# A change to a kernel

A Trainium2 kernel in raw Bass. Each change is traced through the code before it is run; then its result is given, and at the end why.

## The inputs

From the reference program:

~~~python
kernel_name = 'mk_decoder_postln_d1_seqx_r8_6158b8'
~~~

The reference program's inputs, by name, type and shape:

~~~text
x: float32 [32, 64, 128]
ctx_1024: float32 [32, 64, 128]
L0_attn_in_proj_w: float32 [384, 128]
L0_attn_in_proj_b: float32 [384]
L0_attn_out_proj_w: float32 [128, 128]
L0_attn_out_proj_b: float32 [128]
L0_xattn_Wq: float32 [128, 128]
L0_xattn_bq: float32 [128]
L0_xattn_Wk: float32 [128, 128]
L0_xattn_bk: float32 [128]
L0_xattn_Wv: float32 [128, 128]
L0_xattn_bv: float32 [128]
L0_xattn_Wo: float32 [128, 128]
L0_xattn_bo: float32 [128]
L0_ffn_sW1: float32 [1, 128, 512]
L0_ffn_sb1: float32 [1, 512]
L0_ffn_sW2: float32 [1, 512, 128]
L0_ffn_sb2: float32 [1, 128]
L0_ffn_rW1: float32 [15, 128, 256]
L0_ffn_rb1: float32 [15, 256]
L0_ffn_rW2: float32 [15, 256, 128]
L0_ffn_rb2: float32 [15, 128]
L0_ffn_gW: float32 [128, 15]
L0_ffn_gb: float32 [15]
~~~

## The kernel

This version passes the check below. Parts that the changes do not touch are left out, as marked.

~~~python
from contextlib import ExitStack
import concourse.bass as bass
from concourse import mybir
F32 = mybir.dt.float32
I32 = mybir.dt.int32
BF16 = mybir.dt.bfloat16
ALU = mybir.AluOpType
ACT = mybir.ActivationFunctionType
AX_X = mybir.AxisListType.X
P = 128
E = 128
S, B = 32, 64
T = S * B
NG = T // P
NC = 4
# ... lines 16 to 19 left out
EPS = 1e-5
W_Q, W_K, W_V, W_O, X_Q, X_K, X_V, X_O = (i * E for i in range(8))
C_ID = 0
# ... lines 23 to 32 left out
NE = 15
FE = 256
NX = NE + 2
TOPK = 3
EW = FE + 2 * E + 2
ROOM = T + P
NT = (TOPK * T + NE * (P - 1)) // P
# ... lines 40 to 61 stand in the diff
        def sem(name):
            return ctx.enter_context(nc.semaphore(name))
        psum = ctx.enter_context(nc.psum_tensor("psum", [P, 8 * 512], F32))
        bank = [psum[:, 512 * i:512 * i + 512] for i in range(8)]
# ... lines 66 to 98 left out
        expert_w = sb("expert_w", [P, NX, EW])
# ... lines 100 to 117 stand in the diff
        run_over = sb("run_over", [P, RUNS + 2])
# ... lines 119 to 128 stand in the diff
        probs_turned = turned_room[:, 0:1024].rearrange("p (a b) -> p a b", a=2)
        head_out = turned_room[:, 1024:1024 + 2 * P].rearrange("p (a b) -> p a b", a=2)
        q_heads_room = q_heads[:, :, :, :].rearrange("p a b c -> p (a b c)")
        k_heads_room = k_heads[:, :, :, :].rearrange("p a b c -> p (a b c)")
        v_blocks_room = v_blocks[:, :, :].rearrange("p b e -> p (b e)")
        x2_pre = x1_pre
        bn3 = probs[:, 2, 0:NG * 6].rearrange("p (g a) -> p g a", g=NG)
        mean_var3 = probs[:, 2, NG * 6:NG * 8].rearrange("p (g a) -> p g a", g=NG)
        rstd3 = probs[:, 2, NG * 8:NG * 9]
        nmean3 = probs[:, 2, NG * 9:NG * 10]
        var_eps3 = probs[:, 2, NG * 10:NG * 11]
        newton3 = probs[:, 2, NG * 11:NG * 12]
        selected = probs[:, 0, 0:4 * TOPK * NE].rearrange("p (a b) -> p a b", b=NE)
        one_hot = probs[:, 0, 256:256 + 4 * TOPK * NE].rearrange("p (g k e) -> p g k e", g=4, k=TOPK)
        gates = probs[:, 1, 0:NG * (NE + 1)].rearrange("p (g e) -> p g e", g=NG)
        ctx_room = expert_w[:, 0:6, 0:512]
        ctx_row, kT, v_turned = ctx_room[:, 0:2, :], ctx_room[:, 2:4, :], ctx_room[:, 4:6, :]
        x1T_room = xT
        x1T_out = x1T_room.rearrange("p (o l c t n) -> p c n l t o", o=OCT, l=4, c=NC, t=16, n=2)
        q_heads2 = q_heads_room.rearrange("p (a b h) -> p a b h", a=2, h=4)
        probs2 = k_heads_room[:, 0:3072].rearrange("p (a b) -> p a b", a=3)
# ... lines 150 to 160 stand in the diff
        b2_blocks = v_pairs_room[:, 0:8 * E].rearrange("p (h a) -> p h a", h=2)
        routed_y = [q_heads_room[:, 0:2048].rearrange("p (g e) -> p g e", e=E),
# ... lines 163 to 166 left out
        h_shared = [xT[:, :].rearrange("p (a b c) -> p a b c", a=2, b=2),
# ... lines 168 to 175 stand in the diff
        o += 4 * P
        y_tile = k_heads_room[:, o:o + NB * E].rearrange("p (a b) -> p a b", a=NB)
        ident = consts[:, C_ID:C_ID + P]
# ... lines 179 to 213 left out
        s_head_psum = sem("s_head_psum")
# ... lines 215 to 221 left out
        s_small = sem("s_small")
        s_b2 = sem("s_b2")
        s_router_ready = sem("s_router_ready")
# ... lines 225 to 230 left out
        s_chosen = sem("s_chosen")
# ... lines 232 to 242 stand in the diff
        s_landed = sem("s_landed")
        s_x_tile = [sem(f"s_x_tile{k}") for k in range(NB)]
        s_tile_turned = sem("s_tile_turned")
        s_x_tileT = sem("s_x_tileT")
        s_staged = sem("s_staged")
# ... lines 248 to 259 stand in the diff
        s_gatesT = sem("s_gatesT")
        s_acc = sem("s_acc")
# ... lines 262 to 264 left out
        s_ln3 = sem("s_ln3")
        s_rstd3 = sem("s_rstd3")
        s_final = sem("s_final")
        s_final_v = sem("s_final_v")
# ... lines 269 to 301 left out
        s_x2 = sem("s_x2")
        block = ctx.enter_context(nc.Block(no_gpsimd_drain=True))
        SP = mybir.EngineType.SP
        SCALE1 = float(D) ** -0.5
        SCALE2 = float(E) ** -0.5
        CTX_EARLY = 5
# ... lines 308 to 324 stand in the diff
            return stage[:, t % NS, :]
        def shared_bank(k, a):
            return bank[2 * (k % 2) + a]
        def store(queue, c, i):
            dst = out.rearrange("(j c n) (h b) e -> c (n h) b j e", j=PAIRS, c=NC, h=2)[c, i, :, :, :]
            queue.dma_start(dst, acc[:, 4 * c + i, :]).then_inc(s_out, 16)
        @block.sync
        def _(sp):
# ... lines 333 to 357 left out
            sp.dma_start(x_rows[:, :, :], x_n).then_inc(s_x_rows, 16)
# ... lines 359 to 362 left out
            v_by_batch(2)
# ... lines 364 to 370 stand in the diff
            for c in range(NC):
# ... lines 372 to 376 left out
            for c in range(NC):
                for h in range(2):
                    sp.dma_start(x1[:, 4 * c + h:4 * c + 4:2, :],
                                 x1_scr.rearrange("(h q x) e -> h q x e", h=2, q=P)[h][:, 2 * c:2 * c + 2, :]
                                 ).then_inc(s_x1_loaded[c], 16)
            sp.wait_ge(s_k_heads2, OCT)
            sp.wait_ge(s_v_pairs, OCT)
# ... lines 384 to 449 stand in the diff
        def _(pe):
# ... lines 451 to 677 left out
            def shared_out(c, j):
                if j == 0:
# ... lines 680 to 683 left out
                    if c == 1:
                        pe.wait_ge(s_acc, 1)
# ... lines 686 to 692 stand in the diff
# ... lines 693 to 882 left out
            def tile_turned(t):
# ... lines 884 to 890 stand in the diff
# ... lines 891 to 896 left out
            def tile_out(t):
                pe.wait_ge(s_h_tile, t + 1)
                if t >= 2:
                    pe.wait_ge(s_y_tile, t - 1)
                for a in range(2):
                    mm = pe.matmul(bank[6 + t % 2][:, 0:E], h_tile[:, t % 2, a, :],
# ... lines 903 to 909 stand in the diff
                    tile_turned(i)
                if 1 <= i < NT + 1:
                    tile_in(i - 1)
                if i == 2:
                    pe.wait_ge(s_acc, 2)
# ... lines 915 to 920 left out
        def _(act):
# ... lines 922 to 939 left out
            def k_masked(c):
# ... lines 941 to 943 left out
                for h in range(4):
                    a = act.activation(k_heads[:, c % 2, h, :], bank[1][:, :], ACT.Identity, bias=bias_k_masked[:, h:h + 1],
                                       scale=m_h4[:, h:h + 1])
                a.then_inc(s_k_heads, 1)
            def exps(g):
                act.wait_ge(s_shifted, g + 1)
                if g >= 3:
                    act.wait_ge(s_probs_turned, g - 2)
                act.activation(probs[:, g % 3, :], bank[2 + g % 2][:, :], ACT.Exp, scale=SCALE1).then_inc(s_exps, 1)
            def u_out(g):
                act.wait_ge(s_head_psum, g + 1)
# ... lines 955 to 1024 left out
            def x2T_out(c):
                act.wait_ge(s_x2_turned, c + 1)
                act.copy(x2T[:, 512 * c:512 * c + 512], bank[CHAIN_BANK[c]]).then_inc(s_x2T, 1)
            def x2_apply(c):
                act.wait_ge(s_nmean2, c + 1)
                for j in range(4):
                    act.activation(x2[:, 4 * c + j, :], x2_pre[:, c % 2, j, :], ACT.Identity, bias=nmean2[:, c % 2, j:j + 1],
                                   scale=rstd2[:, c % 2, j:j + 1]).then_inc(s_x2, 1)
# ... lines 1033 to 1042 stand in the diff
                    act.wait_ge(s_cross_proj, c - 1)
                act.copy(o_rowsT[:, c % 2, :], bank[CHAIN_BANK[c]]).then_inc(s_o_rowsT, 1)
            def gates_out(h):
                act.wait_ge(s_gates_turned, h + 1)
                act.copy(gatesT[:, h, :], bank[7][:, P * h:P * h + P]).then_inc(s_gatesT, 1)
# ... lines 1048 to 1084 left out
            u_out(5)
            exps(9)
            exps(10)
            k_masked(3)
            exps(11)
            u_out(6)
            u_out(7)
            exps(12)
# ... lines 1093 to 1105 left out
            u_out(15)
            x1T_by_octet(2)
            x1T_by_octet(3)
            k_masked2(2)
            q_masked_first(slice(0, 2))
            q_masked_first(slice(2, 8))
            v_apart(2)
            exps2(0)
# ... lines 1114 to 1130 left out
            x2_apply(0)
# ... lines 1132 to 1138 stand in the diff
            exp_logits(0)
# ... lines 1140 to 1155 left out
            exps2(15)
# ... lines 1157 to 1163 stand in the diff
            u2_out(15)
# ... lines 1165 to 1167 left out
            shared_gelu(1)
# ... lines 1169 to 1177 stand in the diff
            shared_gelu(4)
# ... lines 1179 to 1182 left out
            def applied3(first, count, half):
                act.wait_ge(s_nmean3, half)
                for g in range(first, first + count):
# ... lines 1186 to 1192 stand in the diff
                    t = i
# ... lines 1194 to 1196 left out
                    for a in range(2):
                        ins = act.activation(h_tile[:, t % 2, a, :], bank[2 + t % 2][:, P * a:P * a + P], ACT.Gelu,
                                             bias=tile_weights(t)[:, EW - 2 + a:EW - 1 + a])
                    ins.then_inc(s_h_tile, 1)
                if i >= 1:
# ... lines 1202 to 1217 stand in the diff
            dve.memset(ones[:, :], 1.0).then_inc(s_ones, 1)
# ... lines 1219 to 1221 left out
            dve.tensor_tensor(bias_k_masked[:, :], m_h4, bias_cols[:, 1:2].broadcast_to([P, 4]), ALU.mult).then_inc(s_prep, 1)
            dve.memset(mean_var2[:, :, :, 2:3], EPS)
            dve.memset(more_sum[:, 0, :], 0.0)
            dve.memset(totals[:, 1, :], 1.0)
            dve.memset(run_over[:, 0:1], 1.0)
# ... lines 1227 to 1233 stand in the diff
                dve.wait_ge(s_first_proj, 2)
                for h in range(4):
                    ins = dve.tensor_scalar(k_heads[:, 0, h, 0:P], bank[5][:, 0:P], m_h4[:, h:h + 1], bias_k_masked[:, h:h + 1],
                                            ALU.mult, ALU.add)
                ins.then_inc(s_k_start, 1)
# ... lines 1239 to 1390 left out
            def routed(ins):
                step[0] += 1
                ins.then_inc(s_routed, 1)
                dve.wait_ge(s_routed, step[0])
            def route_top(c):
# ... lines 1396 to 1416 left out
                dve.tensor_tensor(route_exp[:, :, :], route_in[:, :, 0:NE + TOPK],
                                  route_in[:, :, NE:NE + 1].broadcast_to([P, 4, NE + TOPK]), ALU.subtract).then_inc(s_logits_shifted, 1)
            def route_slots(c):
                dve.wait_ge(s_ranks, c + 1)
                dve.tensor_tensor(selected[:, :, :].rearrange("p (g k) e -> p g k e", k=TOPK), one_hot[:, :, :, :],
                                  bank[CHAIN_BANK[c]][:, 0:64].rearrange("p (g e) -> p g e", e=16)[:, :, 0:NE]
                                  .unsqueeze(2).broadcast_to([P, 4, TOPK, NE]), ALU.mult).then_inc(s_selected, 1)
                dve.wait_ge(s_selected, c + 1)
                with nc.allow_low_precision(reason="whole numbers below 2**24"):
# ... lines 1426 to 1449 stand in the diff
                                         in0=x2[:, 4 * c:4 * c + 4, :], scalar=2.0,
                                         in1=bank[SHARED_BANK[c]].rearrange("p (g e) -> p g e", e=E),
                                         op0=ALU.mult, op1=ALU.add).then_inc(s_acc, 1)
# ... lines 1453 to 1597 left out
# ... lines 1598 to 1609 stand in the diff
            flat = totals[:, 2:NL, :].rearrange("p c e -> p (c e)")
            routed(dve.tensor_tensor(by_level, flat.unsqueeze(2).broadcast_to([P, NC * NE, NJ]),
# ... lines 1612 to 1614 left out
            for c in range(NL):
                ins = dve.tensor_tensor(by_expert[:, c, :, :], totals[:, c, :].unsqueeze(1).broadcast_to([P, NE, NE]),
# ... lines 1617 to 1626 stand in the diff
            routed(dve.tensor_tensor(totals[:, :, :], totals[:, :, :], run_end[:, :, :], ALU.subtract))
# ... lines 1628 to 1631 left out
            routed(dve.tensor_tensor(run_data[:, :, :], run_data[:, :, :],
                                     run_over[:, 0:RUNS + 1].unsqueeze(1).broadcast_to([P, 2, RUNS + 1]), ALU.mult))
# ... lines 1634 to 1640 stand in the diff
            def expert_staged(t, expert_of):
                if t % 4 == 0:
                    expert_of = nc.values_load_multi_w_load_instructions(
                        tile_of(t, 1), engines=[mybir.EngineType.DVE], min_val=0, max_val=NE,
                        skip_runtime_bounds_check_because="the table counts the experts that end before the tile")[1]
                if t >= NS:
                    dve.wait_ge(s_tile_out, t - NS + 1)
# ... lines 1648 to 1659 stand in the diff
                    dve.wait_ge(s_tile_psum, t - 1)
# ... lines 1661 to 1686 stand in the diff
                    ins = dve.bn_stats(bn3[:, 4 * c + j, :], acc[:, 4 * c + j, :])
                ins.then_inc(s_y_sum, 1)
                dve.wait_ge(s_y_sum, 4 * c + TOPK + 1)
                for j in range(4):
                    ins = dve.bn_aggr(mean_var3[:, 4 * c + j, :], bn3[:, 4 * c + j, :])
# ... lines 1692 to 1700 stand in the diff
                routed(dve.tensor_scalar(rstd3[:, gs].bitcast(I32), var_eps3[:, gs].bitcast(I32), 1, None, ALU.logical_shift_right))
                routed(dve.tensor_scalar(rstd3[:, gs].bitcast(I32), rstd3[:, gs].bitcast(I32), -1.0, float(0x5f3759df),
                                         ALU.mult, ALU.add))
            def root_newton(c0, c1):
                gs = slice(4 * c0, 4 * c1)
                routed(dve.scalar_tensor_tensor(out=newton3[:, gs], in0=var_eps3[:, gs], scalar=-0.5, in1=rstd3[:, gs],
                                                op0=ALU.mult, op1=ALU.mult))
                routed(dve.tensor_tensor(newton3[:, gs], newton3[:, gs], rstd3[:, gs], ALU.mult))
                routed(dve.scalar_tensor_tensor(out=rstd3[:, gs], in0=newton3[:, gs], scalar=1.5, in1=rstd3[:, gs],
                                                op0=ALU.add, op1=ALU.mult))
            def sum_mean(c0, c1):
                gs = slice(4 * c0, 4 * c1)
                dve.scalar_tensor_tensor(out=nmean3[:, gs], in0=mean_var3[:, gs, 0], scalar=-1.0,
                                         in1=rstd3[:, gs], op0=ALU.mult, op1=ALU.mult).then_inc(s_nmean3, 1)
            def sum_applied(first, count, root):
                dve.wait_ge(s_nmean3, root)
                for g in range(first, first + count):
                    dve.tensor_scalar(acc[:, g, :], acc[:, g, :], rstd3[:, g:g + 1], nmean3[:, g:g + 1],
                                      ALU.mult, ALU.add).then_inc(s_final_v, 1)
# ... lines 1720 to 1723 left out
            for t in range(NT):
                xinT_out(t)
                if t == 3:
# ... lines 1727 to 1759 stand in the diff
            sum_applied(4 * (NC - 1), 2, 3)
        @block.gpsimd
        def _(pool):
            pool.memset(v_blocks[:, B // 4:B, :].rearrange("p b e -> p (b e)"), 0.0).then_inc(s_v_zero, 1)
            pool.memset(minus_half[:, :], -0.5)
            def x_biased(c):
                if c == 0:
                    pool.wait_ge(s_x_rows, 16)
                    pool.wait_ge(s_bias_rows, 16)
                pool.tensor_tensor(x_rows[:, 4 * c:4 * c + 4, :], x_rows[:, 4 * c:4 * c + 4, :],
                                   bias_rows[:, R_BO:R_BO + E].unsqueeze(1).broadcast_to([P, 4, E]), ALU.add).then_inc(s_x_biased, 1)
            def normalise(g):
                pool.wait_ge(s_inv_sums, 2 * (g + 1))
                pool.tensor_tensor(probs[:, g % 3, :].rearrange("p (a t) -> p a t", t=S),
                                   probs[:, g % 3, :].rearrange("p (a t) -> p a t", t=S),
                                   inv_sums[:, g % 2, :].unsqueeze(2).broadcast_to([P, 16, S]), ALU.mult).then_inc(s_probs, 1)
# ... lines 1776 to 1785 left out
            def x1_biased(c):
                pool.wait_ge(s_x1_loaded[c], 32)
                pool.tensor_tensor(x1[:, 4 * c:4 * c + 4, :], x1[:, 4 * c:4 * c + 4, :],
                                   bias_rows[:, R_XO:R_XO + E].unsqueeze(1).broadcast_to([P, 4, E]), ALU.add).then_inc(s_x1_biased, 1)
# ... lines 1790 to 1792 left out
            def scatter(first, count):
                for n in range(first, first + count):
# ... lines 1795 to 1806 stand in the diff
# ... lines 1807 to 1854 left out
# ... lines 1855 to 1870 stand in the diff
        return np.asarray(inputs[name])
# ... lines 1872 to 1891 left out
        axis=1).astype(np.float32)
# ... lines 1893 to 1905 left out
    a["g_b"] = f("L0_ffn_gb")
# ... lines 1907 to 1914 stand in the diff
# ... lines 1915 to 1924 left out
~~~

## The check

Each version is built for the chip and then run in the instruction-level simulator with its race detector on. The run must end, and the outputs must be finite and agree with the reference within bounds. A version can fail by a data race, a semaphore race, a deadlock, NaN or inf, wrong values, a read of memory that it has not written, or a refusal by the build. The simulator fills memory that was never written with NaN and refuses most reads of bytes that still belong to an earlier tile.

## Change 1, to the kernel above

~~~diff
--- before.py
+++ after.py
@@ -40,22 +40,21 @@
 TABLE = NT + -NT % 4
 NL = NC + 2
 RUNS = NL * NE
-DONE_BY = tuple((4 * P * TOPK * (c + 1) + NE * (P - 1)) // P for c in range(NC))
 SOON = (NC - 1) * 4 * TOPK
 NB = 8
+NY = 4
 NS = 5
-XW = E + 2
-ROWS = NE * ROOM + P
+ROWS = NE * ROOM + TABLE * P
 K_IOTA, K_BASE, K_T, K_TP, K_J = 0, NE, 2 * NE, 2 * NE + TABLE, 2 * NE + 2 * TABLE
 K_L = K_J + T // P
 K_FIRST = K_L + NE * NE
 K_RUN = K_FIRST + NE
 K_END = K_RUN + RUNS + 1
-def build(nc, x_t, x_n, ctx_k, ctx_v, w_pack, c_pack, b_row, e_w, e_b2, g_w, g_b, k_row, dst_rows, out):
+def build(nc, x_t, x_n, ctx_k, ctx_v, w_pack, c_pack, b_row, e_w, e_b2, g_w, g_b, k_row, out):
     v_scr = nc.dram_tensor("v_scr", [T, E], F32).ap()
     x1_scr = nc.dram_tensor("x1_scr", [T, E], F32).ap()
-    x_srt = nc.dram_tensor("x_srt", [ROWS, XW], F32).ap()
-    y_tok = nc.dram_tensor("y_tok", [NT * P + TOPK * T, E], F32).ap()
+    x_srt = nc.dram_tensor("x_srt", [ROWS, E], F32).ap()
+    y_srt = nc.dram_tensor("y_srt", [ROWS, E], F32).ap()
     with ExitStack() as ctx:
         def sb(name, shape, dt=F32):
             return ctx.enter_context(nc.sbuf_tensor(name, shape, dt))
@@ -100,18 +99,15 @@
         router_w = sb("router_w", [P, NE])
         router_b = sb("router_b", [P, NE])
         row_consts = sb("row_consts", [P, K_END])
-        result_rows = sb("result_rows", [P, NG * TOPK + TABLE], I32)
         tri = sb("tri", [P, P], BF16)
         ones = sb("ones", [P, P], BF16)
-        pad = sb("pad", [P, XW])
+        gate_cols = sb("gate_cols", [P, NG, TOPK])
         route_in = sb("route_in", [P, 4, NE + 8])
         route_exp = sb("route_exp", [P, 4, NE + TOPK])
         chosen = sb("chosen", [P, NG, NE], BF16)
         chosen_sum = sb("chosen_sum", [P, NE])
         carry = sb("carry", [P, NC + 1, NE], BF16)
-        y_rows = sb("y_rows", [P, TABLE], I32)
         slot = sb("slot", [P, NG * TOPK], mybir.dt.uint32)
-        ends = sb("ends", [P, NE], I32)
         totals = sb("totals", [P, NL, NE])
         more_sum = sb("more_sum", [P, NL + 1, NE])
         run_end = sb("run_end", [P, NL, NE])
@@ -119,10 +115,10 @@
         run_data = sb("run_data", [P, 2, RUNS + 1])
         tile_data = sb("tile_data", [P, 32])
         t_data = sb("t_data", [P, 32], I32)
-        used_f = sb("used_f", [1, TABLE])
-        done_count = sb("done_count", [1, 2])
+        late_f = sb("late_f", [1, NB])
+        used_f = sb("used_f", [1, NC, TABLE])
         t_late = sb("t_late", [1, NB], I32)
-        t_landed = sb("t_landed", [1, 2, NB], I32)
+        t_landed = sb("t_landed", [1, NC, NY], I32)
         logit_sum = sb("logit_sum", [P, NG])
         top_experts = sb("top_experts", [P, 4, 8], mybir.dt.uint32)
         x1 = x_rows
@@ -150,11 +146,10 @@
         o_rowsT = k_heads_room[:, 3072:4096].rearrange("p (a b) -> p a b", a=2)
         out_cols = turned_room[:, :].rearrange("p (a b) -> p a b", a=2)
         out_rows = v_rows[:, :, :].rearrange("p g e -> p (g e)").rearrange("p (a b) -> p a b", a=2)
-        o = NG * TOPK * XW
+        o = NG * TOPK * P
         q_row = v_blocks_room[:, o:o + 512]
         qT = v_blocks_room[:, o + 512:o + 1536].rearrange("p (a b) -> p a b", a=2)
-        payloads = v_blocks_room[:, 0:NG * TOPK * XW].rearrange("p (g k e) -> p g k e", g=NG, k=TOPK)
-        x2 = payloads[:, :, 0, 0:E]
+        x2 = v_blocks_room[:, 0:NG * E].rearrange("p (g e) -> p g e", g=NG)
         acc = x_rows
         ctx_kv_room = k_heads2[:, :, :, :].rearrange("p a o m -> p (a o m)")
         v_pairs_room = v_pairs[:, :, :, :, :].rearrange("p g a b c -> p (g a b c)")
@@ -168,8 +163,8 @@
                     turned_room[:, :].rearrange("p (a b c) -> p a b c", a=2, b=2)]
         table_room = k_heads_room[:, 0:RUNS * NE]
         stage = ctx_kv_room[:, 0:NS * EW].rearrange("p (a b) -> p a b", a=NS)
-        x_tile = k_heads_room[:, 0:NB * XW].rearrange("p (a b) -> p a b", a=NB)
-        o = NB * XW
+        x_tile = k_heads_room[:, 0:NB * E].rearrange("p (a b) -> p a b", a=NB)
+        o = NB * E
         x_tileT = k_heads_room[:, o:o + 2 * P].rearrange("p (a b) -> p a b", a=2)
         o += 2 * P
         h_tile = k_heads_room[:, o:o + 4 * P].rearrange("p (a f b) -> p a f b", a=2, f=2)
@@ -232,11 +227,8 @@
         s_ranks = sem("s_ranks")
         s_slots = sem("s_slots")
         s_selected = sem("s_selected")
-        s_payload_gates = sem("s_payload_gates")
-        s_payloads = sem("s_payloads")
         s_scattered = sem("s_scattered")
         s_ends = sem("s_ends")
-        s_filled = sem("s_filled")
         s_late_rows = sem("s_late_rows")
         s_late = sem("s_late")
         s_tables = sem("s_tables")
@@ -248,12 +240,11 @@
         s_tile_psum = sem("s_tile_psum")
         s_h_tile = sem("s_h_tile")
         s_tile_out = sem("s_tile_out")
-        s_y_rows = sem("s_y_rows")
         s_y_tile = sem("s_y_tile")
-        s_y_scattered = [sem(f"s_y_scattered{k}") for k in range(NB)]
-        s_y_loaded = [sem(f"s_y_loaded{c}") for c in range(NC - 1)]
+        s_y_stored = [sem(f"s_y_stored{k}") for k in range(NY)]
+        s_y_got = [sem(f"s_y_got{c}") for c in range(NC - 1)]
         s_y_sum = sem("s_y_sum")
-        s_y_last = [sem(f"s_y_last{k}") for k in range(TOPK)]
+        s_y_last = [sem(f"s_y_last{j}") for j in range(4)]
         s_nmean3 = sem("s_nmean3")
         s_gates = sem("s_gates")
         s_gates_turned = sem("s_gates_turned")
@@ -308,17 +299,9 @@
         LAST_BANK = (7, 1, 2, 3)
         NORM_V = 14
         CHAIN_BANK = (5, 4, 5, 4)
-        RELOAD_LAG = 9
-        RELOAD_LAST = 57
-        SUMS_AT = (39, 48, 57)
-        ROOTS_AT = 52
+        SUMS_AT = (42, 57)
         SHARED_TILES = (8, 14, 20, 26)
         SHARED_BANK = (6, 6, 5, 4)
-        def reload_y(queue, c):
-            for k in range(TOPK):
-                queue.dma_start(routed_y[k][:, 4 * c:4 * c + 4, :],
-                                y_tok[NT * P:NT * P + TOPK * T, :].rearrange("(k p g) e -> k p g e", g=NG, p=P)[k][:, 4 * c:4 * c + 4, :]
-                                ).then_inc(s_y_loaded[c] if c < NC - 1 else s_y_last[k], 16)
         def tile_of(m, what):
             return t_data[m // 32 * 32 + what:m // 32 * 32 + what + 1, m % 32:m % 32 + 4]
         def tile_weights(t):
@@ -364,7 +347,6 @@
             v_by_batch(3)
             ctx_loaded(1, 0)
             ctx_loaded(1, 1)
-            sp.dma_start(result_rows[:, :], dst_rows).then_inc(s_small, 16)
             sp.dma_start(router_w[:, :], g_w).then_inc(s_small, 16)
             sp.dma_start(router_b[:, :], g_b.partition_broadcast(P)).then_inc(s_small, 16)
             sp.dma_start(row_consts[:, :], k_row.partition_broadcast(P)).then_inc(s_small, 16)
@@ -384,66 +366,44 @@
             sp.dma_start(expert_w[:, :, :], e_w.rearrange("x p f -> p x f")).then_inc(s_expert_w, 16)
             sp.wait_ge(s_out_psum, NP)
             sp.dma_start(b2_blocks, e_b2.rearrange("p (h a) -> p h a", h=2)).then_inc(s_b2, 16)
-            sp.wait_ge(s_router_ready, 5)
-            sp.dma_start(x_srt[NE * ROOM:ROWS, :], pad[:, :]).then_inc(s_filled, 16)
-            sp.wait_ge(s_ends, 1)
-            for e in range(0, NE, 4):
-                k = min(4, NE - e)
-                ends_of = nc.values_load_multi_w_load_instructions(
-                    ends[0:1, e:e + k], engines=[SP], min_val=0, max_val=NE * ROOM - P,
-                    skip_runtime_bounds_check_because="an expert has room for every token")[1]
-                for j in range(k):
-                    sp.dma_start(x_srt[bass.ds(ends_of[j], P), :], pad[:, :]).then_inc(s_filled, 16)
-            def landed_by(n, least):
-                return [sp.value_load(t_landed[0:1, n, k:k + 1], min_val=16 * (least // NB), max_val=16 * (TABLE // NB))
-                        for k in range(NB)]
             late_rows = 16 * (1 + TOPK * NG - SOON)
             sp.wait_ge(s_late, 1)
-            rows_of = [sp.value_load(t_late[0:1, k:k + 1], min_val=16, max_val=late_rows) for k in range(NB)]
+            rows_of = [sp.value_load(t_late[0:1, k:k + 1], min_val=16, max_val=late_rows) for k in (3, 7)]
             sp.wait_ge(s_tables, 1)
-            sp.wait_ge(s_filled, 16 * (NE + 1))
             sp.wait_ge(s_scattered, 16 * (SOON - 1))
+            def row_of(t):
+                return nc.values_load_multi_w_load_instructions(
+                    tile_of(t, 0), engines=[SP], min_val=0, max_val=NE * ROOM + P * (TABLE - 1),
+                    skip_runtime_bounds_check_because="the table ends at the last tile's row")[1]
+            def x_loaded(t, rows):
+                sp.dma_start(x_tile[:, t % NB, :], x_srt[bass.ds(rows[t // 4][t % 4], P), :]).then_inc(s_x_tile[t % NB], 16)
+            def y_stored(t, rows):
+                sp.wait_ge(s_y_tile, t + 1)
+                if t >= NY:
+                    sp.wait_ge(s_y_stored[t % NY], 16 * (t // NY))
+                sp.dma_start(y_srt[bass.ds(rows[t // 4][t % 4], P), :], y_tile[:, t % NB, :]).then_inc(s_y_stored[t % NY], 16)
+            rows = {}
+            for t in range(NB):
+                if t % 4 == 0:
+                    rows[t // 4] = row_of(t)
+                    sp.wait_ge(s_late_rows, rows_of[t // 4])
+                x_loaded(t, rows)
+            sp.wait_ge(s_late_rows, late_rows)
             for t in range(NT):
-                if t % 4 == 0:
-                    row_of = nc.values_load_multi_w_load_instructions(
-                        tile_of(t, 0), engines=[SP], min_val=0, max_val=NE * ROOM,
-                        skip_runtime_bounds_check_because="the table ends at the last tile's row")[1]
-                if t < NB:
-                    sp.wait_ge(s_late_rows, rows_of[t])
-                else:
-                    if t == NB:
-                        sp.wait_ge(s_late_rows, late_rows)
-                    sp.wait_ge(s_y_tile, t - NB + 1)
-                    sp.wait_ge(s_y_rows, (t - NB) // 4 + 1)
-                sp.dma_start(x_tile[:, t % NB, :], x_srt[bass.ds(row_of[t % 4], P), :]).then_inc(s_x_tile[t % NB], 16)
-                if t == NB - 1:
-                    sp.wait_ge(s_landed, 1)
-                    landed = landed_by(0, NE)
-                if t == 2 * NB:
-                    landed_all = landed_by(1, TOPK * T // P)
-                for c in range(NC - 2):
-                    if t == DONE_BY[c] + RELOAD_LAG:
-                        for k in range(NB):
-                            sp.wait_ge(s_y_scattered[k], 16 * -(-(DONE_BY[c] - k) // NB))
-                        reload_y(sp, c)
-                if t == RELOAD_LAST:
-                    for k in range(NB):
-                        sp.wait_ge(s_y_scattered[k], landed[k])
-                    reload_y(sp, NC - 2)
-            for g in range(4):
+                if t + NB < NT:
+                    if t % 4 == 0:
+                        rows[(t + NB) // 4] = row_of(t + NB)
+                    sp.wait_ge(s_tile_turned, t + 1)
+                    x_loaded(t + NB, rows)
+                y_stored(t, rows)
+                if t % 4 == 3:
+                    del rows[t // 4]
+            for c in range(NC - 1):
+                for g in range(4):
+                    sp.wait_ge(s_final, 4 * c + g + 1)
+                    store(sp, c, g)
+            for g in range(2):
                 sp.wait_ge(s_final_v, g + 1)
-                store(sp, 0, g)
-            for k in range(NB):
-                sp.wait_ge(s_y_scattered[k], landed_all[k])
-            reload_y(sp, NC - 1)
-            for g in range(4):
-                sp.wait_ge(s_final, g + 1)
-                store(sp, 1, g)
-            for g in range(4):
-                sp.wait_ge(s_final, 5 + g)
-                store(sp, NC - 2, g)
-            for g in range(2):
-                sp.wait_ge(s_final_v, 5 + g)
                 store(sp, NC - 1, g)
             sp.wait_ge(s_out, 16 * NC * PAIRS)
         @block.tensor
@@ -686,7 +646,7 @@
                     if c == 2:
                         pe.wait_ge(s_selected, NC - 1)
                     if c == NC - 1:
-                        pe.wait_ge(s_ends, 2)
+                        pe.wait_ge(s_ends, 1)
                     pe.matmul(bank[SHARED_BANK[c]][:, :], gatesT[:, c // 2, :], b2_blocks[:, c % 2, :], start=True, stop=False,
                               skip_group_check=True)
                 o = bank[SHARED_BANK[c]][:, E * j:E * j + E]
@@ -884,7 +844,7 @@
                 pe.wait_ge(s_x_tile[t % NB], 16 * (t // NB + 1))
                 if t >= 2:
                     pe.wait_ge(s_x_tileT, t - 1)
-                pe.transpose(bank[t % 2][:, 0:P], x_tile[:, t % NB, 0:E], ident).then_inc(s_tile_turned, 1)
+                pe.transpose(bank[t % 2][:, 0:P], x_tile[:, t % NB, :], ident).then_inc(s_tile_turned, 1)
             def tile_in(t):
                 pe.wait_ge(s_x_tileT, t + 1)
                 pe.wait_ge(s_staged, t + 1)
@@ -903,7 +863,7 @@
                                    tile_weights(t)[:, FE + E * a:FE + E * a + E], start=(a == 0), stop=(a == 1))
                 mm.then_inc(s_tile_out, 1)
             pe.wait_ge(s_h_shared, 4 * NC)
-            pe.wait_ge(s_ends, 2)
+            pe.wait_ge(s_ends, 1)
             pe.wait_ge(s_slots, NC)
             for i in range(NT + 2):
                 if i < NT:
@@ -1033,10 +993,6 @@
             def exp_logits(c):
                 act.wait_ge(s_logits_shifted, 2 * c + 2)
                 act.activation(route_exp[:, :, :], route_exp[:, :, :], ACT.Exp).then_inc(s_logit_exps, 1)
-            def payload(c):
-                act.wait_ge(s_x2, 4 * c + 4)
-                for k in range(1, TOPK):
-                    act.copy(payloads[:, 4 * c:4 * c + 4, k, 0:E], x2[:, 4 * c:4 * c + 4, :]).then_inc(s_payloads, 1)
             def orT_out(c):
                 act.wait_ge(s_o_turned, c + 1)
                 if c >= 2:
@@ -1132,7 +1088,6 @@
             u2_out(4)
             x2T_out(0)
             exps2(8)
-            payload(0)
             q_masked2(3, range(0, 2))
             u2_out(5)
             u2_out(6)
@@ -1157,7 +1112,6 @@
             u2_out(12)
             orT_out(2)
             u2_out(13)
-            payload(1)
             exp_logits(1)
             shared_gelu(0)
             u2_out(14)
@@ -1169,9 +1123,7 @@
             x2_apply(3)
             gates_out(0)
             exp_logits(2)
-            payload(2)
             x2T_out(3)
-            payload(3)
             exp_logits(3)
             shared_gelu(2)
             shared_gelu(3)
@@ -1186,7 +1138,7 @@
                     act.activation(acc[:, g, :], acc[:, g, :], ACT.Identity, bias=nmean3[:, g:g + 1],
                                    scale=rstd3[:, g:g + 1]).then_inc(s_final, 1)
             def root3():
-                act.wait_ge(s_ln3, 2 * NC + 1)
+                act.wait_ge(s_ln3, 2 * NC)
                 act.activation(rstd3[:, 4 * (NC - 1):NG], rstd3[:, 4 * (NC - 1):NG], ACT.Sqrt).then_inc(s_rstd3, 1)
             for i in range(NT + 1):
                 if i < NT:
@@ -1202,16 +1154,14 @@
                     t = i - 1
                     act.wait_ge(s_tile_out, t + 1)
                     if t >= NB:
-                        act.wait_ge(s_y_scattered[t % NB], 16 * (t // NB))
-                    act.activation(y_tile[:, t % NB, :], bank[6 + t % 2][:, 0:E], ACT.Copy,
-                                   scale=x_tile[:, t % NB, E:E + 1]).then_inc(s_y_tile, 1)
-                if i in (ROOTS_AT + 4, ROOTS_AT + 5):
-                    applied3(4 + 2 * (i - ROOTS_AT - 4), 2, 1)
+                        act.wait_ge(s_y_stored[t % NY], 16 * ((t - NB) // NY + 1))
+                    act.copy(y_tile[:, t % NB, :], bank[6 + t % 2][:, 0:E]).then_inc(s_y_tile, 1)
+            applied3(0, 4 * (NC - 2), 1)
             applied3(4 * (NC - 2), 4, 2)
             root3()
             applied3(NG - 2, 2, 3)
             for g in range(2):
-                act.wait_ge(s_final, 9 + g)
+                act.wait_ge(s_final, 4 * (NC - 1) + 1 + g)
                 store(act, NC - 1, 2 + g)
         @block.vector
         def _(dve):
@@ -1227,7 +1177,6 @@
             dve.memset(run_over[:, RUNS + 1:RUNS + 2], 0.0)
             dve.memset(run_data[:, 0, RUNS:RUNS + 1], float(NE * ROOM))
             dve.memset(tile_data[:, :], 0.0)
-            dve.memset(pad[:, :], 0.0).then_inc(s_router_ready, 1)
             dve.tensor_copy(tri[:, :], consts[:, C_TRI:C_TRI + P]).then_inc(s_router_ready, 1)
             def k_masked_first():
                 dve.wait_ge(s_prep, 2)
@@ -1426,24 +1375,20 @@
                     dve.tensor_reduce(slot[:, 12 * c:12 * c + 12], selected[:, :, :], AX_X, ALU.add).then_inc(s_slots, 1)
             def route_gates(c):
                 lsc = logit_sum[:, 4 * c:4 * c + 4]
-                gate = payloads[:, 4 * c:4 * c + 4, :, E]
+                gate = gate_cols[:, 4 * c:4 * c + 4, :]
                 dve.wait_ge(s_logit_exps, c + 1)
                 routed(dve.tensor_reduce(lsc, route_exp[:, :, 0:NE], AX_X, ALU.add))
                 routed(dve.reciprocal(lsc, lsc))
-                dve.tensor_tensor(gate, route_exp[:, :, NE:NE + TOPK], lsc.unsqueeze(2).broadcast_to([P, 4, TOPK]),
-                                  ALU.mult).then_inc(s_payload_gates, 1)
+                dve.tensor_tensor(gate, route_exp[:, :, NE:NE + TOPK], lsc.unsqueeze(2).broadcast_to([P, 4, TOPK]), ALU.mult)
                 routed(dve.tensor_tensor(route_in[:, :, 0:NE], route_exp[:, :, 0:NE], lsc.unsqueeze(2).broadcast_to([P, 4, NE]), ALU.mult))
                 dve.tensor_tensor(gates[:, 4 * c:4 * c + 4, 0:NE], route_in[:, :, 0:NE], chosen[:, 4 * c:4 * c + 4, :],
                                   ALU.mult).then_inc(s_gates, 1)
             def router_ready():
                 dve.memset(gates[:, :, NE:NE + 1], 1.0).then_inc(s_router_ready, 1)
-                dve.wait_ge(s_small, 64)
+                dve.wait_ge(s_small, 48)
                 dve.tensor_copy(run_data[:, 1, :], row_consts[:, K_RUN:K_END])
                 dve.tensor_scalar(carry[:, 0, :], row_consts[:, K_BASE:K_BASE + NE], 1.0 / P, None, ALU.mult).then_inc(s_router_ready, 1)
-                dve.wait_ge(s_head_psum, NG)
-                dve.tensor_copy(payloads[:, :, :, E + 1].bitcast(I32),
-                                result_rows[:, 0:NG * TOPK].rearrange("p (g k) -> p g k", k=TOPK)).then_inc(s_router_ready, 1)
-                dve.wait_ge(s_router_ready, 5)
+                dve.wait_ge(s_router_ready, 3)
             def shared_result(c):
                 dve.wait_ge(s_shared_out, c + 1)
                 dve.scalar_tensor_tensor(out=acc[:, 4 * c:4 * c + 4, :],
@@ -1598,12 +1543,11 @@
             route_slots(3)
             count_bank = bank[CHAIN_BANK[3]]
             so_far = count_bank[:, 64:64 + NC * NE].rearrange("p (c e) -> p c e", c=NC)
-            dve.tensor_copy(ends[:, :], so_far[:, NC - 1, :]).then_inc(s_ends, 1)
             dve.tensor_tensor(totals[:, 0, :], so_far[:, NC - 2, :], row_consts[:, K_FIRST:K_FIRST + NE], ALU.is_ge)
             dve.tensor_tensor(totals[:, 2:NL, :], so_far, row_consts[:, K_BASE:K_BASE + NE].unsqueeze(1).broadcast_to([P, NC, NE]),
                               ALU.subtract).then_inc(s_ends, 1)
             shared_result(0)
-            dve.wait_ge(s_ends, 2)
+            dve.wait_ge(s_ends, 1)
             NJ = T // P - 1
             by_level = table_room[:, 0:NC * NE * NJ].rearrange("p (r j) -> p r j", j=NJ)
             by_expert = table_room.rearrange("p (c e j) -> p c e j", c=NL, j=NE)
@@ -1617,10 +1561,10 @@
                                         row_consts[:, K_L:K_FIRST].rearrange("p (e j) -> p e j", j=NE), ALU.mult)
             routed(ins)
             routed(dve.tensor_reduce(more_sum[:, 1:NL + 1, :], by_expert, AX_X, ALU.add))
-            dve.tensor_scalar(used_f[:, 0:NB], row_consts[0:1, K_T:K_T + NB], more_sum[0:1, 1, NE - 1:NE],
+            dve.tensor_scalar(late_f[:, :], row_consts[0:1, K_T:K_T + NB], more_sum[0:1, 1, NE - 1:NE],
                               float(16 * (TOPK * NG - SOON)), ALU.is_ge, ALU.mult)
             routed(dve.tensor_tensor(run_end[:, :, :], more_sum[:, 1:NL + 1, :], more_sum[:, 0:NL, :], ALU.subtract))
-            dve.tensor_scalar(t_late[:, :], used_f[:, 0:NB], 16.0, None, ALU.add).then_inc(s_late, 1)
+            dve.tensor_scalar(t_late[:, :], late_f[:, :], 16.0, None, ALU.add).then_inc(s_late, 1)
             routed(dve.tensor_tensor(run_end[:, :, :], run_end[:, :, :],
                                      more_sum[:, 0:NL, NE - 1:NE].broadcast_to([P, NL, NE]), ALU.add))
             dve.tensor_scalar(run_over[:, 1:RUNS + 1], run_end[:, :, :].rearrange("p c e -> p (c e)"), place, None, ALU.is_le)
@@ -1634,7 +1578,6 @@
             routed(dve.tensor_reduce(tile_data[:, 0:2], run_data[:, :, :], AX_X, ALU.add))
             routed(dve.scalar_tensor_tensor(out=tile_data[:, 0:1], in0=place, scalar=float(P), in1=tile_data[:, 0:1],
                                             op0=ALU.mult, op1=ALU.add))
-            routed(dve.tensor_scalar(tile_data[:, 0:1], tile_data[:, 0:1], float(NE * ROOM), None, ALU.min))
             routed(dve.transpose(run_data[0:64, 0, 0:32], tile_data[0:64, :]))
             dve.tensor_copy(t_data[0:64, :], run_data[0:64, 0, 0:32]).then_inc(s_tables, 1)
             dve.wait_ge(s_tables, 1)
@@ -1648,12 +1591,6 @@
                 dve.tensor_copy(stage[:, t % NS, :],
                                 expert_w[:, bass.ds(expert_of[t % 4], 1), :].rearrange("p a b -> p (a b)")).then_inc(s_staged, 1)
                 return expert_of
-            def tile_rows(first):
-                n = min(4, NT - first)
-                for t in range(first, first + n):
-                    dve.wait_ge(s_x_tile[t % NB], 16 * (t // NB + 1))
-                dve.tensor_tensor(y_rows[:, first:first + n], x_tile[:, first % NB:first % NB + n, E + 1].bitcast(I32),
-                                  result_rows[:, NG * TOPK + first:NG * TOPK + first + n], ALU.max).then_inc(s_y_rows, 1)
             def xinT_out(t):
                 dve.wait_ge(s_tile_turned, t + 1)
                 if t >= 2:
@@ -1661,26 +1598,37 @@
                 dve.tensor_copy(x_tileT[:, t % 2, :], bank[t % 2][:, 0:P]).then_inc(s_x_tileT, 1)
             expert_of = None
             def tiles_landed():
-                routed(dve.tensor_copy(done_count[:, :], more_sum[0:1, NL - 1:NL + 1, NE - 1]))
-                for n in range(2):
-                    routed(dve.tensor_scalar(used_f[:, :], row_consts[0:1, K_T:K_T + TABLE], done_count[:, n:n + 1], 16.0,
-                                             ALU.is_lt, ALU.mult))
-                    with nc.allow_low_precision(reason="whole numbers below 2**24"):
-                        ins = dve.tensor_reduce(t_landed[0:1, n, :], used_f[:, :].rearrange("p (j k) -> p k j", k=NB), AX_X, ALU.add)
-                    if n == 0:
-                        routed(ins)
-                ins.then_inc(s_landed, 1)
+                routed(dve.tensor_tensor(used_f[:, :, :], row_consts[0:1, K_T:K_T + TABLE].unsqueeze(1).broadcast_to([1, NC, TABLE]),
+                                         more_sum[0:1, NL + 1 - NC:NL + 1, NE - 1:NE].broadcast_to([1, NC, TABLE]), ALU.is_lt))
+                routed(dve.tensor_scalar(used_f[:, :, :], used_f[:, :, :], 16.0, None, ALU.mult))
+                with nc.allow_low_precision(reason="whole numbers below 2**24"):
+                    dve.tensor_reduce(t_landed[0:1, :, :], used_f[:, :, :].rearrange("p c (j k) -> p c k j", k=NY),
+                                      AX_X, ALU.add).then_inc(s_landed, 1)
             def added(c, k):
-                if c < NC - 1:
-                    dve.wait_ge(s_y_loaded[c], 16 * TOPK)
-                else:
-                    dve.wait_ge(s_y_last[k], 16)
                 if k == 0:
+                    dve.wait_ge(s_y_got[c], 16 * 4 * TOPK)
                     dve.wait_ge(s_acc, c + 1)
+                    dve.wait_ge(s_gates, NC)
                 else:
                     dve.wait_ge(s_y_sum, 4 * c + k)
-                dve.tensor_tensor(acc[:, 4 * c:4 * c + 4, :], acc[:, 4 * c:4 * c + 4, :],
-                                  routed_y[k][:, 4 * c:4 * c + 4, :], ALU.add).then_inc(s_y_sum, 1)
+                for g in range(4 * c, 4 * c + 4):
+                    ins = dve.scalar_tensor_tensor(out=acc[:, g, :], in0=routed_y[k][:, g, :], scalar=gate_cols[:, g, k:k + 1],
+                                                   in1=acc[:, g, :], op0=ALU.mult, op1=ALU.add)
+                ins.then_inc(s_y_sum, 1)
+            def added_last(j):
+                g = 4 * (NC - 1) + j
+                dve.wait_ge(s_y_last[j], 16 * TOPK)
+                for k in range(TOPK):
+                    routed(dve.scalar_tensor_tensor(out=acc[:, g, :], in0=routed_y[k][:, g, :], scalar=gate_cols[:, g, k:k + 1],
+                                                    in1=acc[:, g, :], op0=ALU.mult, op1=ALU.add))
+                routed(dve.bn_stats(bn3[:, g, :], acc[:, g, :]))
+                dve.bn_aggr(mean_var3[:, g, :], bn3[:, g, :]).then_inc(s_y_sum, 1)
+            def last_stats():
+                gs = slice(4 * (NC - 1), NG)
+                dve.wait_ge(s_y_sum, 4 * (NC - 1) + 4)
+                dve.tensor_scalar(var_eps3[:, gs], mean_var3[:, gs, 1], EPS, None, ALU.add).then_inc(s_ln3, 1)
+                dve.wait_ge(s_ln3, 2 * (NC - 1) + 1)
+                dve.reciprocal(rstd3[:, gs], var_eps3[:, gs]).then_inc(s_ln3, 1)
             def sum_stats(c):
                 dve.wait_ge(s_y_sum, 4 * c + TOPK)
                 for j in range(4):
@@ -1692,9 +1640,6 @@
                 ins.then_inc(s_ln3, 1)
                 dve.wait_ge(s_ln3, 2 * c + 1)
                 dve.tensor_scalar(var_eps3[:, 4 * c:4 * c + 4], mean_var3[:, 4 * c:4 * c + 4, 1], EPS, None, ALU.add).then_inc(s_ln3, 1)
-                if c == NC - 1:
-                    dve.wait_ge(s_ln3, 2 * c + 2)
-                    dve.reciprocal(rstd3[:, 4 * c:4 * c + 4], var_eps3[:, 4 * c:4 * c + 4]).then_inc(s_ln3, 1)
             def root_seed(c0, c1):
                 gs = slice(4 * c0, 4 * c1)
                 dve.wait_ge(s_ln3, 2 * c1)
@@ -1727,33 +1672,28 @@
                     shared_result(2)
                 if t == SHARED_TILES[-1] + 2:
                     shared_result(NC - 1)
-                if t % 4 == 1:
-                    tile_rows(t - 1)
-                if t == ROOTS_AT:
-                    root_seed(0, NC - 2)
-                    root_newton(0, NC - 2)
-                if t == ROOTS_AT + 1:
-                    root_newton(0, NC - 2)
-                if t == ROOTS_AT + 2:
-                    root_newton(0, NC - 2)
-                    sum_mean(0, NC - 2)
-                if t == ROOTS_AT + 3:
-                    sum_applied(0, 4, 1)
-                for c in range(NC - 1):
+                for c in range(NC - 2):
                     if t - SUMS_AT[c] in (0, 1, 2):
                         added(c, t - SUMS_AT[c])
                     if t == SUMS_AT[c] + 3:
                         sum_stats(c)
                 if NS <= t + 2 < NT:
                     expert_of = expert_staged(t + 2, expert_of)
+            root_seed(0, NC - 2)
+            for n in range(3):
+                root_newton(0, NC - 2)
+            sum_mean(0, NC - 2)
+            for k in range(TOPK):
+                added(NC - 2, k)
+            sum_stats(NC - 2)
             root_seed(NC - 2, NC - 1)
             for n in range(3):
                 root_newton(NC - 2, NC - 1)
             sum_mean(NC - 2, NC - 1)
-            added(NC - 1, 0)
-            added(NC - 1, 1)
-            added(NC - 1, 2)
-            sum_stats(NC - 1)
+            dve.wait_ge(s_acc, NC)
+            for j in range(4):
+                added_last(j)
+            last_stats()
             dve.wait_ge(s_rstd3, 1)
             root_newton(NC - 1, NC)
             sum_mean(NC - 1, NC)
@@ -1795,12 +1735,11 @@
                     g, k = n // TOPK, n % TOPK
                     if n % 12 == 0:
                         pool.wait_ge(s_slots, g // 4 + 1)
-                        pool.wait_ge(s_payload_gates, g // 4 + 1)
-                        pool.wait_ge(s_payloads, 2 * (g // 4) + 2)
+                        pool.wait_ge(s_x2, g + 4)
                     if n == SOON:
                         pool.wait_ge(s_late_rows, 16)
                     pool.indirect_dma_start(out=x_srt, out_offset=bass.IndirectOffsetOnAxis(
-                        ap=slot[:, n:n + 1], axis=0), in_=payloads[:, g, k, :], in_offset=None).then_inc(s_scattered if 1 <= n < SOON else s_late_rows, 16)
+                        ap=slot[:, n:n + 1], axis=0), in_=x2[:, g, :], in_offset=None).then_inc(s_scattered if 1 <= n < SOON else s_late_rows, 16)
             normalise(0)
             normalise(1)
             normalise(2)
@@ -1855,16 +1794,19 @@
             scatter(15, 3)
             rsqrt2(3)
             scatter(18, 30)
-            for t in range(NT):
-                pool.wait_ge(s_y_tile, t + 1)
-                pool.wait_ge(s_y_rows, t // 4 + 1)
-                pool.indirect_dma_start(out=y_tok, out_offset=bass.IndirectOffsetOnAxis(
-                    ap=y_rows[:, t:t + 1].bitcast(mybir.dt.uint32), axis=0),
-                    in_=y_tile[:, t % NB, :], in_offset=None).then_inc(s_y_scattered[t % NB], 16)
+            pool.wait_ge(s_landed, 1)
+            landed = [[pool.value_load(t_landed[0:1, c, k:k + 1], min_val=16 * (max(NE, 4 * TOPK * (c + 1)) // NY),
+                                       max_val=16 * (TABLE // NY)) for k in range(NY)] for c in range(NC)]
+            for c in range(NC):
+                for k in range(NY):
+                    pool.wait_ge(s_y_stored[k], landed[c][k])
+                pool.wait_ge(s_late_rows, 16 * (1 + TOPK * NG - SOON))
+                for n in range(4 * TOPK * c, 4 * TOPK * (c + 1)):
+                    g, k = n // TOPK, n % TOPK
+                    pool.indirect_dma_start(out=routed_y[k][:, g, :], out_offset=None, in_=y_srt,
+                                            in_offset=bass.IndirectOffsetOnAxis(ap=slot[:, n:n + 1], axis=0)
+                                            ).then_inc(s_y_got[c] if c < NC - 1 else s_y_last[g % 4], 16)
             pool.wait_ge(s_scattered, 16 * (SOON - 1))
-            pool.wait_ge(s_late_rows, 16 * (1 + TOPK * NG - SOON))
-            for k in range(NB):
-                pool.wait_ge(s_y_scattered[k], 16 * len(range(k, NT, NB)))
 def layout(inputs):
     import numpy as np
     def f(name):
@@ -1907,8 +1849,6 @@
     e, t = np.arange(NE), np.arange(TABLE)
     a["k_row"] = np.concatenate([e, ROOM * e, t, P * t, P * np.arange(T // P),
                                  (e[None, :] <= e[:, None]).ravel(), ROOM * e + P, np.tile(e, NL), [NE]]).astype(np.float32)
-    rows = NT * P + np.arange(TOPK)[None, None, :] * T + np.arange(NG)[None, :, None] + NG * p[:, None, None]
-    a["dst_rows"] = np.concatenate([rows.reshape(P, NG * TOPK), P * t[None, :] + p[:, None]], axis=1).astype(np.int32)
     return {k: np.ascontiguousarray(v) for k, v in a.items()}
 def kernel(**inputs):
     import numpy as np
~~~

### Trace

1. The hunks, in order.
- Constants: `DONE_BY` and `XW` go, `NY = 4` comes, `ROWS = NE * ROOM + TABLE * P`, and `y_tok` becomes `y_srt`.
- SBUF: `result_rows`, `pad`, `y_rows`, `ends` and `done_count` go. `gate_cols` and `late_f` come, `used_f` and `t_landed` grow.
- Views: `x2` is dense in `v_blocks_room`; `x_tile` rows are E wide.
- - Semaphores: `s_filled`, `s_payloads`, `s_payload_gates`, `s_y_rows`, `s_y_scattered` and `s_y_loaded` go; `s_y_stored[4]` and `s_y_got[3]` come, and `s_y_last` goes from 3 to 4.
- Tuning: the reload constants go, `SUMS_AT = (42, 57)`.
- SP: the pad fills and reloads go; SP stores y tiles to `y_srt`.
- PE: `s_ends` 2 becomes 1; the transpose reads whole rows.
- ACT: `payload` goes, the y copy is unscaled, `applied3` moves.
- DVE: gates go to `gate_cols`, the row clamp goes, new `tiles_landed`, `added`, `added_last`, `last_stats`.
- Pool: scatters `x2`, then gathers `y_srt` into `routed_y`.
- Host: `dst_rows` goes.

2. Sizes. T = 2048, NG = 16, ROOM = 2176. NT = (6144 + 1905) // 128 = 62, TABLE = 64, ROWS = 32640 + 8192 = 40832. The greatest row, `NE * ROOM + P * (TABLE - 1)`, is 40704, and 40704 + 128 = 40832, so every dynamic slice fits.

3. Do the startup counts still meet? `s_small` loses one of four DMAs and its wait is 48. In the printed lines `s_router_ready` now counts `tri`, the gates memset and `carry`, which is 3, the value waited. `s_ends` has one increment and the waits say 1. Other waits on `s_router_ready` may be left out.

4. The scatter. SOON = 36, so `s_scattered` gets n = 1..35 (35 × 16) and `s_late_rows` gets n = 0 and 36..47, 13 × 16 = 208. Pool waits `s_late_rows` 16 before n = 36. SP takes thresholds for tiles 3 and 7 only. `late_f` is 192 from the first tile past the early ones, so it rises with the tile, and the threshold of tile 3 covers tiles 0..3. Pool's `pool.wait_ge(s_x2, g + 4)` matches four increments per `x2_apply`. Closed.

5. Can an x slot be overwritten early? `x_loaded(t + 8)` follows `sp.wait_ge(s_tile_turned, t + 1)`. The transpose is now the only reader of `x_tile`, since the gate scaling from column E and `tile_rows` are gone. At t = 0 tile 8 enters slot 0 after turn 1; at t = 53 tile 61 enters slot 5 after turn 54. Each `s_x_tile[k]` has one DMA in flight. Rows for group 15 are loaded at t = 52 and kept through t = 61. Closed.

6. The y slots. `y_stored(t)` waits `16 * (t // 4)` on `s_y_stored[t % 4]`, so one store is in flight per semaphore. ACT at t = 8 waits for 16 on semaphore 0, which is store 0; at t = 61, `16 * (53 // 4 + 1)` = 224 is fourteen stores on semaphore 1, ending with tile 53. This is the right slot, 53 % 8 = 5 = 61 % 8. Closed.

7. Gathers. `more_sum[0:1, 3:7]` gives tiles used through chunk c, counted by phase t % 4. For 15 tiles the phases have 4, 4, 4, 3, and `min_val` is 48 = 16 × 3. Pool waits the landed counts, then issues 12 gathers on `s_y_got[c]`, matched by 192. `s_y_last[j]` gets three, matched by 48. DVE first waits on gathers at t = 42, while chunk 0 ends by tile 26; chunk 1 ends by tile 38 against t = 57. No cycle appears. The rooms of `routed_y[1]` and `[2]` are in lines left out, so whether an earlier gather meets a live neighbour is not decided.

8. Final sums. `gate_cols` is written before the later `s_gates` increment on the same FIFO engine, and `added` waits for `s_gates` NC. `s_y_sum` reaches 12 after three chunks, then four `bn_aggr` make 16, the value in `last_stats`. `s_ln3` goes 6, 7, 8, and `root3` waits for 8. `s_final` reaches 14; SP waits for 1..12 and ACT for 13 and 14. `s_final_v` reaches 2. All meet.

9. Who writes `x_srt` before SP reads it? In the old code `pad` was stored to `x_srt[NE * ROOM:ROWS, :]` and to 128 rows from each expert's end, with `sp.wait_ge(s_filled, 16 * (NE + 1))` before the loads. All three go. In the printed code the only writer left is the scatter, 16 × 3 × 128 = 6144 rows. SP loads 62 × 128 = 7936 rows. The row blocks are distinct, so 1792 rows are read that no printed line has written. They are the tails of each expert's last tile and, with the clamp gone, whole spare tiles at 32640 + 128t.

10. Does that padding stay harmless? `x_srt` is a scratch `dram_tensor`, so these rows carry NaN by the check's rule. They land in `x_tile` partitions and enter `pe.transpose(bank[t % 2][:, 0:P], x_tile[:, t % NB, :], ident)`. The Trainium skill's TensorE page describes a transpose as a matmul in transpose mode with identity, `out = in.T @ identity`. If arithmetic, NaN × 0 spreads a tail row's NaN to every token column of the tile, live tokens included. If pure movement, NaN stays in its own column, then through `Gelu` and the second matmul in its own row of `y_srt`, which no slot gathers. The skill does not say which happens to NaN.

11. Even with containment, NaN passes through `x_tile`, PSUM, `x_tileT`, `h_tile` and `y_tile`, so values on the way are not finite. The removal did not depend on padding indices alone: the zeros in the first E columns also kept these operands finite.

12. Weighing. Semaphore counts, slots and bounds hold in the printed lines. The certain fault is the load of unwritten `x_srt` rows on every run, 1792 of them. It should show as NaN, in live outputs if the transpose mixes rows and otherwise in intermediate tiles. Its one escape is a pure-movement transpose and a check that looks at outputs alone, where the ungathered padding rows would never surface. Second, and only possible, is the hidden placement of `routed_y` under earlier gathers. The forecast is NaN from the unfilled padding.

Verdict before the run: it produces NaN or inf (chance of passing: 40 in 100).

### Result

The version produced NaN or inf.

~~~text
NonfiniteError: x_srt has 4480 nan elements, 27.34375%
~~~

## Trying a fix

Step 9 found it. The 4480 NaN elements are 35 rows of E = 128; 27.34375% makes the load 16384 elements, one tile with 93 rows written. The repair here writes tails and spare tiles before SP loads them; filling DRAM cures every load at its source.

~~~diff
--- before.py
+++ after.py
@@ -109,4 +109,5 @@
         carry = sb("carry", [P, NC + 1, NE], BF16)
         slot = sb("slot", [P, NG * TOPK], mybir.dt.uint32)
+        ends = sb("ends", [P, NE], I32)
         totals = sb("totals", [P, NL, NE])
         more_sum = sb("more_sum", [P, NL + 1, NE])
@@ -151,4 +152,5 @@
         qT = v_blocks_room[:, o + 512:o + 1536].rearrange("p (a b) -> p a b", a=2)
         x2 = v_blocks_room[:, 0:NG * E].rearrange("p (g e) -> p g e", g=NG)
+        pad = v_blocks_room[:, NG * E:NG * E + E]
         acc = x_rows
         ctx_kv_room = k_heads2[:, :, :, :].rearrange("p a o m -> p (a o m)")
@@ -230,4 +232,5 @@
         s_scattered = sem("s_scattered")
         s_ends = sem("s_ends")
+        s_filled = sem("s_filled")
         s_late_rows = sem("s_late_rows")
         s_late = sem("s_late")
@@ -367,8 +370,20 @@
             sp.wait_ge(s_out_psum, NP)
             sp.dma_start(b2_blocks, e_b2.rearrange("p (h a) -> p h a", h=2)).then_inc(s_b2, 16)
+            sp.wait_ge(s_router_ready, 4)
+            for t in range(TOPK * T // P, NT):
+                sp.dma_start(x_srt[NE * ROOM + P * t:NE * ROOM + P * t + P, :], pad).then_inc(s_filled, 16)
+            sp.wait_ge(s_ends, 1)
+            for e in range(0, NE, 4):
+                k = min(4, NE - e)
+                ends_of = nc.values_load_multi_w_load_instructions(
+                    ends[0:1, e:e + k], engines=[SP], min_val=0, max_val=NE * ROOM - P,
+                    skip_runtime_bounds_check_because="an expert has room for every token")[1]
+                for j in range(k):
+                    sp.dma_start(x_srt[bass.ds(ends_of[j], P), :], pad).then_inc(s_filled, 16)
             late_rows = 16 * (1 + TOPK * NG - SOON)
             sp.wait_ge(s_late, 1)
             rows_of = [sp.value_load(t_late[0:1, k:k + 1], min_val=16, max_val=late_rows) for k in (3, 7)]
             sp.wait_ge(s_tables, 1)
+            sp.wait_ge(s_filled, 16 * (NE + NT - TOPK * T // P))
             sp.wait_ge(s_scattered, 16 * (SOON - 1))
             def row_of(t):
@@ -1389,5 +1404,7 @@
                 dve.tensor_copy(run_data[:, 1, :], row_consts[:, K_RUN:K_END])
                 dve.tensor_scalar(carry[:, 0, :], row_consts[:, K_BASE:K_BASE + NE], 1.0 / P, None, ALU.mult).then_inc(s_router_ready, 1)
-                dve.wait_ge(s_router_ready, 3)
+                dve.wait_ge(s_head_psum, NG)
+                dve.memset(pad, 0.0).then_inc(s_router_ready, 1)
+                dve.wait_ge(s_router_ready, 4)
             def shared_result(c):
                 dve.wait_ge(s_shared_out, c + 1)
@@ -1544,4 +1561,5 @@
             count_bank = bank[CHAIN_BANK[3]]
             so_far = count_bank[:, 64:64 + NC * NE].rearrange("p (c e) -> p c e", c=NC)
+            dve.tensor_copy(ends[:, :], so_far[:, NC - 1, :])
             dve.tensor_tensor(totals[:, 0, :], so_far[:, NC - 2, :], row_consts[:, K_FIRST:K_FIRST + NE], ALU.is_ge)
             dve.tensor_tensor(totals[:, 2:NL, :], so_far, row_consts[:, K_BASE:K_BASE + NE].unsqueeze(1).broadcast_to([P, NC, NE]),
~~~

Fifteen tail fills and fourteen spare fills (tiles 48 to 61) give s_filled 16 * 29, awaited before any load. The tails start where the scattered rows end, so the writes are disjoint. The zeros take 128 columns beside x2, free after s_head_psum reaches NG, and ends adds 60 bytes per partition. The main remaining risk is the second fault of step 7: gathers into routed_y now start earlier and may meet live neighbours in left-out rooms. Chance of passing: 66 in 100.

The patched version passed the check.

The pass confirms that tails and spare tiles now hold finite data before SP loads them. The patch cures the fault. It brings back the tail fills, `ends` and the wait on `s_filled`, so SP holds its first tile load for them. That the columns of `pad` are free rests partly on left-out lines, and no hunk ran alone. The patched version was not run on a chip.

## Why change 1 failed

The rule is the check's own: memory that was never written holds NaN, and a load that reads it fails even where no result uses it. Before the change, the stores of `pad` and `sp.wait_ge(s_filled, 16 * (NE + 1))` protected the tile loads, and the clamp to `float(NE * ROOM)` sent every spare tile to the 128 filled rows there. Harm on a chip is unclear: no slot gathers the padding rows, and whether a TensorE transpose carries a NaN into live columns is not settled here.

The trace in hindsight. The forecast of the trace was right, and step 9 decided it. Step 1 is false in saying that `t_landed` grows: `[1, 2, NB]` and `[1, NC, NY]` both hold 16 elements. Step 12 is false in where the NaN shows: "in live outputs if the transpose mixes rows and otherwise in intermediate tiles". The message names `x_srt` itself, so neither the transpose nor the gathers had to be settled, and the "one escape" in step 12 is closed too. Step 10's question about the transpose stays open. Step 7's doubt over the `routed_y` rooms rested on left-out lines. The patched version keeps the gathers and passed, so the check found no fault in them; that settles nothing about the chip.

To carry over. When a change removes padding stores to a scratch DRAM tensor, count the rows the remaining writers cover against the rows the tile loads read. Under this check, unwritten rows that a load reads are reported in the tensor itself, even if no result uses them.
